# Rebalancing of the feed-forward filler against self-attention: source of the score maxima, per-step credits, and the buffer for the transposed tokens in the fp32 feed-forward branch

A Trainium2 kernel in Tile, reviewed for correctness before it was run.

## The reference

~~~python
import numpy as np
import jax
import jax.numpy as jnp
def _softmax(x, axis=-1):
    return jax.nn.softmax(x, axis=axis)
def _gelu(x):
    return jax.nn.gelu(x, approximate=True)
def _silu(x):
    return jax.nn.silu(x)
def _sigmoid(x):
    return jax.nn.sigmoid(x)
def _layernorm(x, axis=-1, eps=1e-05):
    m = jnp.mean(x, axis=axis, keepdims=True)
    v = jnp.var(x, axis=axis, keepdims=True)
    return (x - m) / jnp.sqrt(v + eps)
def _scatter_add(tgt, idx, src, axis=0):
    return tgt.at[idx].add(src)
def _segment_sum(src, seg, n):
    return jax.ops.segment_sum(src, seg, n)
kernel_name = 'mk_decoder_postln_d1_seqx_r4_8301c0'
def setup_inputs(seed: int=0):
    np.random.seed(seed)
    _w = jnp.asarray
    def _rec_inputs():
        import jax
        import jax.numpy as jnp
        _rk = jax.random.key(seed)
        x = -0.0002928 + 1 * jax.random.normal(jax.random.fold_in(_rk, 1), (2, 1024, 256), jnp.float32)
        _lenS = 1024 - jax.random.randint(jax.random.fold_in(_rk, 7), (2,), 0, max(1, 1024 // 4) + 1, jnp.int32)
        _lenS2 = 77 - jax.random.randint(jax.random.fold_in(_rk, 8), (2,), 0, max(1, 77 // 4) + 1, jnp.int32)
        _ctx_1024P = jax.random.normal(jax.random.fold_in(_rk, 11), (2, 16, 256), jnp.float32)
        _ctx_1024c = jax.random.dirichlet(jax.random.fold_in(_rk, 511), 0.3 * jnp.ones((16,), jnp.float32), (2, 77))
        _ctx_1024t = jnp.einsum('bsk,bkd->bsd', _ctx_1024c, _ctx_1024P)
        _ctx_1024t = _ctx_1024t * jax.lax.rsqrt(jnp.mean(jnp.square(_ctx_1024t)) + 1e-12) * 0.953939
        ctx_1024 = -1.39393e-06 + 0.999914 * (_ctx_1024t + 0.3 * jax.random.normal(jax.random.fold_in(_rk, 611), (2, 77, 256), jnp.float32))
        _validS = jnp.arange(1024)[None, :] < _lenS[:, None]
        _validS2 = jnp.arange(77)[None, :] < _lenS2[:, None]
        _causal = jnp.tril(jnp.ones((1024, 1024), dtype=bool))
        mask_SxS2_bf1 = jnp.ones((1024, 77), dtype=bool)
        return (x, ctx_1024, mask_SxS2_bf1)
    x, ctx_1024, mask_SxS2_bf1 = _rec_inputs()
    def _L0_attn_setup():
        import jax, jax.numpy as jnp
        import numpy as np
        N_HEAD = 16
        ROPE_BASE = 10000.0
        def _rotate_half(t):
            d = t.shape[-1] // 2
            return jnp.concatenate([-t[..., d:], t[..., :d]], axis=-1)
        def _rope_cos_sin(T, D, dtype):
            half = D // 2
            theta = 1.0 / ROPE_BASE ** (jnp.arange(half, dtype=dtype) / half)
            pos = jnp.arange(T, dtype=dtype)
            freqs = pos[:, None] * theta[None, :]
            cos = jnp.repeat(jnp.cos(freqs), 2, axis=-1)
            sin = jnp.repeat(jnp.sin(freqs), 2, axis=-1)
            return (cos, sin)
        key = jax.random.key(seed)
        k1, k2, k3 = jax.random.split(key, 3)
        B, T, C = (2, 512, 256)
        x = jax.random.normal(k1, (B, T, C), dtype=jnp.float32)
        w_qkv = jax.random.normal(k2, (C, 3 * C), dtype=jnp.float32) * C ** (-0.5)
        w_proj = jax.random.normal(k3, (C, C), dtype=jnp.float32) * C ** (-0.5)
        return {'x': x, 'w_qkv': w_qkv, 'w_proj': w_proj}
    _L0_attn_all = _L0_attn_setup()
    _L0_attn_in = {k: v for k, v in _L0_attn_all.items() if k in ('w_qkv', 'w_proj')}
    del _L0_attn_all
    def _L0_xattn_setup():
        import jax, jax.numpy as jnp
        import numpy as np
        D_MODEL = 256
        NUM_HEADS = 16
        HEAD_DIM = D_MODEL // NUM_HEADS
        BATCH = 2
        SEQ = 512
        key = jax.random.key(seed)
        ks = jax.random.split(key, 12)
        s = 1.0 / np.sqrt(D_MODEL)
        inp = {'pre_query': jax.random.normal(ks[0], (BATCH, SEQ, D_MODEL), jnp.float32), 'pre_key': jax.random.normal(ks[1], (BATCH, SEQ, D_MODEL), jnp.float32), 'pre_value': jax.random.normal(ks[2], (BATCH, SEQ, D_MODEL), jnp.float32), 'mask': jnp.ones((SEQ, SEQ), dtype=bool), 'Wq': jax.random.normal(ks[3], (D_MODEL, D_MODEL), jnp.float32) * s, 'bq': jax.random.normal(ks[4], (D_MODEL,), jnp.float32) * s, 'Wk': jax.random.normal(ks[5], (D_MODEL, D_MODEL), jnp.float32) * s, 'bk': jax.random.normal(ks[6], (D_MODEL,), jnp.float32) * s, 'Wv': jax.random.normal(ks[7], (D_MODEL, D_MODEL), jnp.float32) * s, 'bv': jax.random.normal(ks[8], (D_MODEL,), jnp.float32) * s, 'Wo': jax.random.normal(ks[9], (D_MODEL, D_MODEL), jnp.float32) * s, 'bo': jax.random.normal(ks[10], (D_MODEL,), jnp.float32) * s}
        return inp
    _L0_xattn_all = _L0_xattn_setup()
    _L0_xattn_in = {k: v for k, v in _L0_xattn_all.items() if k in ('Wq', 'bq', 'Wk', 'bk', 'Wv', 'bv', 'Wo', 'bo')}
    del _L0_xattn_all
    def _L0_ffn_setup():
        import jax, jax.numpy as jnp
        import numpy as np
        D_IN, D_HID = (256, 1024)
        def _ternary(key, shape):
            return jax.random.randint(key, shape, -1, 2).astype(jnp.float32)
        def _tlin(x, w, s):
            return jnp.einsum('bsi,oi->bso', x, w) * s
        key = jax.random.key(seed)
        ks = jax.random.split(key, 12)
        inv = lambda fan: 1.0 / np.sqrt(fan).astype(np.float32)
        return {'x': jax.random.normal(ks[0], (4, 512, D_IN), dtype=jnp.float32), 'w1_w': _ternary(ks[1], (D_HID, D_IN)), 'w1_s': jax.random.uniform(ks[2], (D_HID,), dtype=jnp.float32) * inv(D_IN), 'w2_w': _ternary(ks[3], (D_HID, D_IN)), 'w2_s': jax.random.uniform(ks[4], (D_HID,), dtype=jnp.float32) * inv(D_IN), 'h1_w': _ternary(ks[5], (D_HID, D_HID)), 'h1_s': jax.random.uniform(ks[6], (D_HID,), dtype=jnp.float32) * inv(D_HID), 'h2_w': _ternary(ks[7], (D_HID, D_HID)), 'h2_s': jax.random.uniform(ks[8], (D_HID,), dtype=jnp.float32) * inv(D_HID), 'w3_w': _ternary(ks[9], (D_IN, D_HID)), 'w3_s': jax.random.uniform(ks[10], (D_IN,), dtype=jnp.float32) * inv(D_HID)}
    _L0_ffn_all = _L0_ffn_setup()
    _L0_ffn_in = {k: v for k, v in _L0_ffn_all.items() if k in ('w1_w', 'w1_s', 'w2_w', 'w2_s', 'h1_w', 'h1_s', 'h2_w', 'h2_s', 'w3_w', 'w3_s')}
    del _L0_ffn_all
    return {'x': x, 'ctx_1024': ctx_1024, 'mask_SxS2_bf1': mask_SxS2_bf1, 'L0_attn_w_qkv': _L0_attn_in['w_qkv'], 'L0_attn_w_proj': _L0_attn_in['w_proj'], 'L0_xattn_Wq': _L0_xattn_in['Wq'], 'L0_xattn_bq': _L0_xattn_in['bq'], 'L0_xattn_Wk': _L0_xattn_in['Wk'], 'L0_xattn_bk': _L0_xattn_in['bk'], 'L0_xattn_Wv': _L0_xattn_in['Wv'], 'L0_xattn_bv': _L0_xattn_in['bv'], 'L0_xattn_Wo': _L0_xattn_in['Wo'], 'L0_xattn_bo': _L0_xattn_in['bo'], 'L0_ffn_w1_w': _L0_ffn_in['w1_w'], 'L0_ffn_w1_s': _L0_ffn_in['w1_s'], 'L0_ffn_w2_w': _L0_ffn_in['w2_w'], 'L0_ffn_w2_s': _L0_ffn_in['w2_s'], 'L0_ffn_h1_w': _L0_ffn_in['h1_w'], 'L0_ffn_h1_s': _L0_ffn_in['h1_s'], 'L0_ffn_h2_w': _L0_ffn_in['h2_w'], 'L0_ffn_h2_s': _L0_ffn_in['h2_s'], 'L0_ffn_w3_w': _L0_ffn_in['w3_w'], 'L0_ffn_w3_s': _L0_ffn_in['w3_s']}
def reference(x, ctx_1024, mask_SxS2_bf1, L0_attn_w_qkv, L0_attn_w_proj, L0_xattn_Wq, L0_xattn_bq, L0_xattn_Wk, L0_xattn_bk, L0_xattn_Wv, L0_xattn_bv, L0_xattn_Wo, L0_xattn_bo, L0_ffn_w1_w, L0_ffn_w1_s, L0_ffn_w2_w, L0_ffn_w2_s, L0_ffn_h1_w, L0_ffn_h1_s, L0_ffn_h2_w, L0_ffn_h2_s, L0_ffn_w3_w, L0_ffn_w3_s):
    import jax
    import jax.numpy as jnp
    def _L0_attn_ref(x, w_qkv, w_proj):
        import jax, jax.numpy as jnp
        import numpy as np
        N_HEAD = 16
        ROPE_BASE = 10000.0
        def _rotate_half(t):
            d = t.shape[-1] // 2
            return jnp.concatenate([-t[..., d:], t[..., :d]], axis=-1)
        def _rope_cos_sin(T, D, dtype):
            half = D // 2
            theta = 1.0 / ROPE_BASE ** (jnp.arange(half, dtype=dtype) / half)
            pos = jnp.arange(T, dtype=dtype)
            freqs = pos[:, None] * theta[None, :]
            cos = jnp.repeat(jnp.cos(freqs), 2, axis=-1)
            sin = jnp.repeat(jnp.sin(freqs), 2, axis=-1)
            return (cos, sin)
        B, T, C = x.shape
        H = N_HEAD
        D = C // H
        scale = D ** (-0.5)
        qkv = x @ w_qkv
        q, k, v = jnp.split(qkv, 3, axis=-1)
        to_heads = lambda t: t.reshape(B, T, H, D).transpose(0, 2, 1, 3)
        q, k, v = (to_heads(q), to_heads(k), to_heads(v))
        cos, sin = _rope_cos_sin(T, D, x.dtype)
        q = q * cos + _rotate_half(q) * sin
        k = k * cos + _rotate_half(k) * sin
        att = jnp.einsum('bhtd,bhsd->bhts', q, k) * scale
        causal = jnp.tril(jnp.ones((T, T), dtype=bool))
        att = jnp.where(causal, att, jnp.finfo(att.dtype).min)
        att = jax.nn.softmax(att, axis=-1)
        y = jnp.einsum('bhts,bhsd->bhtd', att, v)
        y = y.transpose(0, 2, 1, 3).reshape(B, T, C)
        return y @ w_proj
    def _L0_xattn_ref(pre_query, pre_key, pre_value, mask, Wq, bq, Wk, bk, Wv, bv, Wo, bo):
        import jax, jax.numpy as jnp
        import numpy as np
        D_MODEL = 256
        NUM_HEADS = 16
        HEAD_DIM = D_MODEL // NUM_HEADS
        BATCH = 2
        SEQ = 512
        b = pre_query.shape[0]
        q = (pre_query @ Wq.T + bq).reshape(b, -1, NUM_HEADS, HEAD_DIM)
        k = (pre_key @ Wk.T + bk).reshape(b, -1, NUM_HEADS, HEAD_DIM)
        v = (pre_value @ Wv.T + bv).reshape(b, -1, NUM_HEADS, HEAD_DIM)
        scores = jnp.einsum('blhd,bLhd->bhlL', q, k) / jnp.sqrt(jnp.float32(HEAD_DIM))
        scores = jnp.where(mask, scores, jnp.float32(-jnp.inf))
        attn = jax.nn.softmax(scores, axis=-1)
        out = jnp.einsum('bhlL,bLhd->blhd', attn, v).reshape(b, -1, D_MODEL)
        return out @ Wo.T + bo
    def _L0_ffn_ref(x, w1_w, w1_s, w2_w, w2_s, h1_w, h1_s, h2_w, h2_s, w3_w, w3_s):
        import jax, jax.numpy as jnp
        import numpy as np
        D_IN, D_HID = (256, 1024)
        def _ternary(key, shape):
            return jax.random.randint(key, shape, -1, 2).astype(jnp.float32)
        def _tlin(x, w, s):
            return jnp.einsum('bsi,oi->bso', x, w) * s
        h = jax.nn.silu(_tlin(x, w1_w, w1_s)) * _tlin(x, w2_w, w2_s)
        h = jax.nn.gelu(_tlin(h, h1_w, h1_s), approximate=False)
        h = jax.nn.gelu(_tlin(h, h2_w, h2_s), approximate=False)
        return _tlin(h, w3_w, w3_s)
    x = _layernorm(x + _L0_attn_ref(x, L0_attn_w_qkv, L0_attn_w_proj), axis=-1)
    x = _layernorm(x + _L0_xattn_ref(x, ctx_1024, ctx_1024, mask_SxS2_bf1, L0_xattn_Wq, L0_xattn_bq, L0_xattn_Wk, L0_xattn_bk, L0_xattn_Wv, L0_xattn_bv, L0_xattn_Wo, L0_xattn_bo), axis=-1)
    x = _layernorm(x + _L0_ffn_ref(x, L0_ffn_w1_w, L0_ffn_w1_s, L0_ffn_w2_w, L0_ffn_w2_s, L0_ffn_h1_w, L0_ffn_h1_s, L0_ffn_h2_w, L0_ffn_h2_s, L0_ffn_w3_w, L0_ffn_w3_s), axis=-1)
    return x
_drawn_inputs = setup_inputs
def setup_inputs(seed=0):
    import zlib
    import numpy as np
    out = dict(_drawn_inputs(seed))
    spreads = {}
    factors = {'L0_xattn_bq': 4.145,
     'L0_xattn_bk': 8.0,
     'L0_ffn_w1_w': 8.0,
     'L0_ffn_w1_s': 8.0,
     'L0_ffn_w2_w': 8.0,
     'L0_ffn_w2_s': 8.0,
     'L0_ffn_h1_w': 8.0,
     'L0_ffn_h1_s': 8.0,
     'L0_ffn_h2_w': 8.0,
     'L0_ffn_h2_s': 8.0,
     'L0_ffn_w3_w': 8.0,
     'L0_ffn_w3_s': 8.0}
    for name, (base, spread) in spreads.items():
        noise = np.random.default_rng([zlib.crc32(name.encode()), seed]).standard_normal(out[name].shape)
        drawn = base * np.exp(spread * noise) if base else spread * noise
        out[name] = jnp.asarray(drawn.astype(out[name].dtype))
    for name, factor in factors.items():
        out[name] = (out[name] * factor).astype(out[name].dtype)
    return out
~~~

## The kernel before

This version passed the check below.

~~~python
from contextlib import ExitStack, contextmanager
from types import SimpleNamespace
import concourse.bass as bass
import concourse.tile as tile
from concourse import mybir
from concourse._compat import with_exitstack
from concourse.masks import make_causal_mask, make_identity
F32 = mybir.dt.float32
BF16 = mybir.dt.bfloat16
U8 = mybir.dt.uint8
U16 = mybir.dt.uint16
I32 = mybir.dt.int32
AF = mybir.ActivationFunctionType
ALU = mybir.AluOpType
AX = mybir.AxisListType
PSUM = bass.MemoryType.PSUM
P = 128
B, T, C, L = 2, 1024, 256, 77
H, D = 16, 16
NG = 4
DV = D + 1
NT = T // P
KC = C // P
FF = 1024
FC = FF // P
KT = 4
KB = KT * P
CHUNKS = ((0, 0, 2), (0, 2, 2), (1, 0, 4), (0, 4, 4), (1, 4, 4))
SLICE = 1024
N12, NH, N3 = FC // 2, FC, 2
NEG = -3.0e38
EPS = 1e-5
@with_exitstack
def kernel_body(ctx: ExitStack, tc: tile.TileContext, a: dict, out: bass.AP):
    nc = tc.nc
    def pool(name, bufs=1, side="left", **kw):
        return ctx.enter_context(tc.tile_pool(name=name, bufs=bufs, side=side, **kw))
    const = pool("const")
    xpool = pool("x")
    wself = pool("wself")
    wcross = pool("wcross")
    keys = pool("keys")
    queries = pool("queries")
    pl = SimpleNamespace()
    @contextmanager
    def part():
        with ExitStack() as mine:
            for name, bufs in (("small", 4), ("work", 2), ("probs", 2)):
                setattr(pl, name, mine.enter_context(tc.tile_pool(name=name, bufs=bufs)))
            for name, bufs in (("ps_u", 1), ("ps_o", 1), ("ps_f", 3)):
                setattr(pl, name, mine.enter_context(tc.tile_pool(name=name, bufs=bufs, space=PSUM)))
            yield mine
    def behind(ins, other, reason):
        tc.add_manual_dep(
            ins,
            other.name,
            mybir.DependencyInfo(mybir.DependencyClass.NoSync, mybir.DependencyReason.DATA),
            reason=reason,
        )
    class Engine:
        strict = False
        def __init__(self, engine):
            self.engine, self.last = engine, None
        def __getattr__(self, name):
            def emit(*args, **kw):
                ins = getattr(self.engine, name)(*args, **kw).ins
                if self.strict and self.last is not None:
                    behind(ins, self.last, "the order of the program")
                self.last = ins
                return ins
            return emit
    pe, dve, act = (Engine(e) for e in (nc.tensor, nc.vector, nc.scalar))
    matmul, filling = pe.matmul, pe.matmul
    @contextmanager
    def in_order():
        for e in (pe, dve, act):
            e.last = None
        Engine.strict = True
        yield
        Engine.strict = False
    def tiled(calls):
        first = None
        for args, kw in calls:
            if first is None or Engine.strict:
                first = matmul(*args, **kw)
                continue
            with tc.high_priority():
                behind(matmul(*args, **kw), first, "one set")
    def bank(name="pm"):
        return pl.ps_f.tile([P, 512], F32, tag="f", name=name)
    def scores_bank(name="su"):
        return [pl.ps_u.tile([P, 2, 512], F32, tag=f"u{i}", name=name) for i in range(2)]
    ident = const.tile([P, P], F32, name="ident")
    make_identity(nc, ident)
    ident_h = const.tile([P, P], BF16, name="ident_h")
    make_identity(nc, ident_h)
    causal = const.tile([P, P], BF16, name="causal")
    make_causal_mask(nc, causal, mask_val=NEG)
    minus_half = const.tile([P, 4], F32, name="minus_half")
    nc.gpsimd.memset(minus_half, -0.5)
    residual = [xpool.tile([P, C], F32, name=f"x_{i}", tag=f"x_{i}") for i in range(3 * KT)]
    xs = {}
    for n, (b, t0, nt) in enumerate(CHUNKS):
        for i in range(nt):
            xs[b, t0 + i] = residual[(0, 2, 4, 8, 0)[n] + i]
    def load_x(b, t):
        nc.sync.dma_start(xs[b, t], a["x"][b, t * P : (t + 1) * P, :])
    load_x(0, 0)
    wqkv = wself.tile([P, KC, 3 * C], F32, name="wqkv")
    nc.scalar.dma_start(wqkv, a["w_qkv"].rearrange("(k p) n -> p k n", p=P))
    rope = wself.tile([P, 2, NT, 2, D], F32, name="rope")
    nc.sync.dma_start(rope, a["rope"])
    for t in range(1, KT):
        load_x(0, t)
    wproj = wself.tile([P, KC, C], F32, name="wproj")
    nc.sync.dma_start(wproj, a["w_proj"].rearrange("(k p) n -> p k n", p=P))
    qk_pads = []
    for i in range(2):
        pad = wself.tile([P, 2, H, 32], F32, name=f"qk_pad{i}")
        nc.gpsimd.memset(pad, 0.0)
        nc.gpsimd.memset(pad[:, 1, :, D : D + 1], -1.0)
        qk_pads.append(pad)
    m_pad, mx_pad = (wself.tile([P, H, 32], F32, name=name) for name in ("m_pad", "mx_pad"))
    for pad in (m_pad, mx_pad):
        nc.gpsimd.memset(pad, 0.0)
    wq = wcross.tile([P, KC, NG, P], F32, name="wq")
    wo = wcross.tile([P, KC, C], F32, name="wo")
    bq = wcross.tile([P, NG], F32, name="bq")
    bk = wcross.tile([P, NG], F32, name="bk")
    bo = wcross.tile([1, C], F32, name="bo")
    ones = wcross.tile([1, P], F32, name="ones")
    nc.gpsimd.memset(ones, 1.0)
    maskq = wcross.tile([P, NT, L], BF16, name="maskq")
    maskk = wcross.tile([P, T], BF16, name="maskk")
    nc.gpsimd.memset(maskk, NEG)
    sc = wcross.tile([P, 4, FC], F32, name="sc")
    s3 = wcross.tile([P, C], F32, name="s3")
    kx = [wcross.tile([P, NG, P], F32, name=f"kx_{b}") for b in range(B)]
    vx = [wcross.tile([P, H * DV + 16], F32, name=f"vx_{b}") for b in range(B)]
    def values_of(v, h):
        return v[..., h * DV : h * DV + 32]
    def heads_of(v):
        return v[..., : H * DV].rearrange("p (h d) -> p h d", h=H)
    def cross_keys():
        with ExitStack() as first:
            wkv = first.enter_context(tc.tile_pool(name="wkv", bufs=1))
            ctx_sb = wkv.tile([L, B, C], F32, name="ctx_sb")
            nc.sync.dma_start(ctx_sb, a["ctx"].rearrange("b l c -> l b c"))
            wk = wkv.tile([P, KC, NG, P], F32, name="wk")
            nc.sync.dma_start(wk, a["wkT"].rearrange("(k p) (g n) -> p k g n", p=P, g=NG))
            wv = wkv.tile([P, KC, C], F32, name="wv")
            nc.sync.dma_start(wv, a["wvT"].rearrange("(k p) n -> p k n", p=P))
            bv = wkv.tile([1, C], F32, name="bv")
            for w, name in ((bk, "bk"), (bv, "bv"), (bq, "bq"), (bo, "bo")):
                nc.sync.dma_start(w, a[name])
            mask_u8 = wkv.tile([P, NT, L], U8, name="mask_u8")
            nc.sync.dma_start(mask_u8, a["mask"].rearrange("(t p) l -> p t l", p=P))
            maskT_u8 = wkv.tile([L, T], U8, name="maskT_u8")
            nc.sync.dma_start(maskT_u8, a["maskT"])
            nc.sync.dma_start(wq, a["wqT"].rearrange("(k p) (g n) -> p k g n", p=P, g=NG))
            nc.sync.dma_start(wo, a["woT"].rearrange("(k p) n -> p k n", p=P))
            dve.tensor_scalar(maskq, mask_u8, 1.0, -NEG, ALU.subtract, ALU.mult)
            dve.tensor_scalar(maskk[:L], maskT_u8, 1.0, -NEG, ALU.subtract, ALU.mult)
            dve.tensor_scalar(bq, bq, 0.25, None, ALU.mult)
            for b in range(B):
                ct = wkv.tile([P, KC, L], F32, name=f"ctxT_{b}")
                pt = bank("pt")
                for k in range(KC):
                    pe.transpose(pt[:, k * L : (k + 1) * L], ctx_sb[:, b, k * P : (k + 1) * P], ident[:L, :L])
                dve.tensor_copy(ct, pt[:, : KC * L].rearrange("p (k l) -> p k l", k=KC))
                yield 1
                nc.gpsimd.memset(kx[b], 0.0)
                pm = bank()
                for g in range(NG):
                    for k in range(KC):
                        matmul(
                            pm[:, g * P : g * P + L], wk[:, k, g, :], ct[:, k, :], start=(k == 0), stop=(k == KC - 1)
                        )
                for g in range(NG):
                    act.activation(kx[b][:, g, :L], pm[:, g * P : g * P + L], AF.Identity, bias=bk[:, g : g + 1])
                yield 1
                nc.gpsimd.memset(vx[b], 1.0)
                pm = bank()
                for k in range(KC):
                    matmul(pm[:L, :C], ct[:, k, :], wv[:, k, :], start=(k == 0), stop=False)
                matmul(pm[:L, :C], ones[:, :L], bv, start=False, stop=True)
                act.copy(heads_of(vx[b])[:L, :, :D], pm[:L, :C].rearrange("p (h d) -> p h d", h=H))
                yield 1
    def add_residual(xt, ps, mv):
        dve.tensor_tensor(xt, ps, xt, ALU.add)
        stats = pl.small.tile([P, 6], F32, tag="stats", name="stats")
        dve.bn_stats(stats, xt)
        dve.bn_aggr(mv, stats)
    def normalize(tiles, mv):
        rstd = pl.small.tile([P, len(tiles)], F32, tag="rstd", name="rstd")
        nc.gpsimd.tensor_scalar(rstd, mv[:, :, 1], EPS, None, ALU.add)
        nc.gpsimd.tensor_tensor(rstd, rstd, minus_half[:, : len(tiles)], ALU.pow)
        for i, xt in enumerate(tiles):
            dve.tensor_scalar(xt, xt, mv[:, i, 0:1], rstd[:, i : i + 1], ALU.subtract, ALU.mult)
    def transposed_tokens(b, t0, n, name="xTc"):
        xT = pl.work.tile([P, KC, n * P], F32, tag=name, name=name, bufs=1)
        for k in range(KC):
            pt = bank("pt")
            for i in range(n):
                pe.transpose(pt[:, i * P : (i + 1) * P], xs[b, t0 + i][:, k * P : (k + 1) * P], ident)
            dve.tensor_copy(xT[:, k, :], pt[:, : n * P])
            yield 0.12 * n
        return xT
    def skewed(n, *stages):
        for t in range(n + len(stages) - 1):
            for s, stage in enumerate(stages):
                if 0 <= t - s < n:
                    yield stage(t - s)
    def turned_maxima(pad):
        pt = bank("pt")
        for g in range(NG):
            pe.transpose(pt[:, g * P : (g + 1) * P], pad[:, 4 * g : 4 * g + 4, :].rearrange("p h d -> p (h d)"), ident)
        return pt
    def add_maxima(pt, q, cols):
        dve.tensor_tensor(q[:, :, cols], pt.rearrange("p (g n) -> p g n", g=NG), q[:, :, cols], ALU.add)
    def finish(b, t0, n, osb, w, bias):
        ys, yTs = {}, {}
        mv = pl.small.tile([P, n, 2], F32, tag="mv", name="mv")
        def divided(i):
            pt = bank("pt")
            for g in range(NG):
                pe.transpose(pt[:, g * P : (g + 1) * P], osb[:, g, i * P : (i + 1) * P], ident)
            pov = pt.rearrange("p (h d) -> p h d", h=H)
            rec = pl.small.tile([P, H, 1], F32, tag="rec", name="rec")
            dve.reciprocal(rec, pov[:, :, D : D + 1])
            ys[i] = pl.work.tile([P, C], F32, tag="y", name="y")
            dve.tensor_tensor(
                ys[i].rearrange("p (h d) -> p h d", h=H), pov[:, :, :D], rec.to_broadcast([P, H, D]), ALU.mult
            )
            return 0.5
        def turned(i):
            pt = bank("pt")
            for k in range(KC):
                pe.transpose(pt[:, k * P : (k + 1) * P], ys[i][:, k * P : (k + 1) * P], ident)
            yTs[i] = pl.work.tile([P, KC, P], F32, tag="yT", name="yT")
            act.copy(yTs[i], pt[:, : KC * P].rearrange("p (k n) -> p k n", k=KC))
            return 0.4
        def projected(i):
            pm = bank()
            for k in range(KC):
                matmul(pm[:, :C], yTs[i][:, k, :], w[:, k, :], start=(k == 0), stop=(bias is None and k == KC - 1))
            if bias is not None:
                matmul(pm[:, :C], ones, bias, start=False, stop=True)
            add_residual(xs[b, t0 + i], pm[:, :C], mv[:, i, :])
            return 0.4
        yield from skewed(n, divided, turned, projected)
        normalize([xs[b, t0 + i] for i in range(n)], mv)
        yield 3
    kTs = [keys.tile([P, NG, KB], F32, name=f"kT{i}") for i in range(3)]
    vs = [keys.tile([P, KT, H * DV + 16], F32, name=f"v{i}") for i in range(3)]
    for t in vs:
        nc.gpsimd.memset(t, 1.0)
    kT, v = ({(0, 0): t[0], (1, 0): t[1], (0, 1): t[2], (1, 1): t[2]} for t in (kTs, vs))
    qs = [queries.tile([P, NG, KB], F32, name=f"q{i}") for i in range(2)]
    turn = [0]
    def sooner_first():
        x = turn[0]
        return 2 * x, 2 * x + 1, 2 - 2 * x, 3 - 2 * x
    def exponentials(su, cols):
        n = cols.stop - cols.start
        halves = [pl.probs.tile([P, 2, n], F32, tag=f"pr{i}", name=f"pr{i}") for i in range(2)]
        turn[0] = 1 - turn[0]
        x, y = turn[0], 1 - turn[0]
        dve.tensor_copy(halves[y], su[y][:, :, cols])
        act.activation(halves[x], su[x][:, :, cols], AF.Exp)
        act.activation(halves[y], halves[y], AF.Exp)
        return halves
    def largest(to, su, groups, r):
        first, other = (t[:, :, : groups * r].rearrange("p j (g r) -> p j g r", g=groups) for t in su)
        if starving[0]:
            aside = pl.probs.tile([P, 2, KB], F32, tag="pr1", name="aside")[:, :, : groups * r]
            aside = aside.rearrange("p j (g r) -> p j g r", g=groups)
            act.copy(aside, other)
            other = aside
        dve.tensor_reduce(to[:, :2], first, AX.X, ALU.max)
        dve.tensor_reduce(to[:, 2:], other, AX.X, ALU.max)
    starving = [True]
    phase = [""]
    def project(b, t0, n, q):
        kb = t0 // KT
        half = D // 2
        xTs = {}
        def turned_tokens(i):
            pt = bank("pt")
            for k in range(KC):
                pe.transpose(pt[:, k * P : (k + 1) * P], xs[b, t0 + i][:, k * P : (k + 1) * P], ident)
            xTs[i] = pl.work.tile([P, KC, P], F32, tag="xT", name="xT")
            act.copy(xTs[i], pt[:, : KC * P].rearrange("p (k n) -> p k n", k=KC))
            return 0.3
        def queries_and_keys(i):
            t, pad = t0 + i, qk_pads[i % 2]
            pq = bank("pq")
            for k in range(KC):
                matmul(pq, xTs[i][:, k, :], wqkv[:, k, : 2 * C], start=(k == 0), stop=(k == KC - 1))
            qk4 = pq.rearrange("p (s h d) -> p s h d", s=2, h=H)
            turned = pl.work.tile([P, 2, H, D], F32, tag="turned", name="turned", bufs=1)
            for lo, hi in ((0, half), (half, 0)):
                dve.tensor_tensor(
                    turned[:, :, :, lo : lo + half],
                    qk4[:, :, :, hi : hi + half],
                    rope[:, 1, t, :, lo : lo + half].unsqueeze(2).to_broadcast([P, 2, H, half]),
                    ALU.mult,
                )
            dve.tensor_tensor(
                pad[:, :, :, :D], qk4, rope[:, 0, t].unsqueeze(2).to_broadcast([P, 2, H, D]), ALU.mult
            )
            add = nc.gpsimd if b or t0 else dve
            add.tensor_tensor(pad[:, :, :, :D], pad[:, :, :, :D], turned, ALU.add)
            return 0.3
        def its_values(i):
            pv = bank("pv")
            for k in range(KC):
                matmul(pv[:, :C], xTs[i][:, k, :], wqkv[:, k, 2 * C :], start=(k == 0), stop=(k == KC - 1))
            act.copy(heads_of(v[b, kb][:, (t0 + i) % KT])[:, :, :D], pv[:, :C].rearrange("p (h d) -> p h d", h=H))
            return 0.3
        def padded(s):
            def of_tile(i):
                pt = bank("pt")
                for g in range(NG):
                    pe.transpose(
                        pt[:, g * P : (g + 1) * P],
                        qk_pads[i % 2][:, s, 4 * g : 4 * g + 4, :].rearrange("p h d -> p (h d)"),
                        ident,
                    )
                pt = pt.rearrange("p (g n) -> p g n", g=NG)
                if s:
                    at = (t0 + i) % KT
                    act.copy(kT[b, kb][:, :, at * P : (at + 1) * P], pt)
                else:
                    dve.tensor_copy(q[:, :, i * P : (i + 1) * P], pt)
                return 0.3
            return of_tile
        def both(*stages):
            return lambda i: sum(stage(i) for stage in stages)
        yield from skewed(n, turned_tokens, both(queries_and_keys, its_values), both(padded(0), padded(1)))
    def spans_of(t):
        kb, i = divmod(t, KT)
        spans = [(kk, 0, KB) for kk in range(kb)]
        if i:
            spans.append((kb, 0, i * P))
        return spans + [(kb, i * P, (i + 1) * P)]
    def maxima(b, t0, n, q):
        late = None
        for i in range(n):
            cols = slice(i * P, (i + 1) * P)
            spans = spans_of(t0 + i)
            part = pl.small.tile([P, len(spans), NG, 4], F32, tag="part", name="part")
            for m, (kk, c0, c1) in enumerate(spans):
                diagonal = m == len(spans) - 1
                r = c1 - c0
                gs = 512 // r
                for g0 in range(0, NG, gs):
                    gm = min(gs, NG - g0)
                    su = scores_bank()
                    calls = []
                    if diagonal:
                        for j in range(4):
                            to = su[j // 2][:, j % 2, :].rearrange("p (g n) -> p g n", g=NG)
                            mask = causal.unsqueeze(1).to_broadcast([P, NG, P])
                            calls.append(((to, ident_h, mask), dict(start=True, stop=False)))
                    for gi in range(gm):
                        for j in range(4):
                            rows = slice(32 * j, 32 * j + 32)
                            calls.append(
                                (
                                    (
                                        su[j // 2][:, j % 2, gi * r : (gi + 1) * r],
                                        q[rows, g0 + gi, cols],
                                        kT[b, kk][rows, g0 + gi, c0:c1],
                                    ),
                                    dict(start=not diagonal, stop=(not diagonal or gi == gm - 1)),
                                )
                            )
                    tiled(calls)
                    turned = turned_maxima(m_pad) if late else None
                    largest(part[:, m, g0 : g0 + gm, :].rearrange("p g j -> p j g"), su, gm, r)
                    if late:
                        add_maxima(turned, q, late)
                        late = None
                    phase[0] = "maxima"
                    yield (1.6 if starving[0] else 2.6) * gm * r / KB
            dve.tensor_reduce(m_pad[:, :, D], part.rearrange("p n g j -> p (g j) n"), AX.X, ALU.max)
            late = cols
            phase[0] = "maxima"
            yield 0.3 if i < n - 1 else 1.6
        add_maxima(turned_maxima(m_pad), q, late)
        yield 1.2
    def weights_and_values(n, steps, q, fill):
        late, po = None, [None]
        def weigh(g, first, last, pr, heads, q0):
            if first:
                po[0] = pl.ps_o.tile([P, n * P], F32, tag="o", name="po")
            tiled(
                ((po[0][32 * j : 32 * j + 32, q0:], heads(j), pr[j // 2][:, j % 2]), dict(start=first, stop=last))
                for j in range(4)
            )
            if last:
                dve.tensor_copy(q[:, g, :], po[0])
        for m, (g, first, last, scores, weights, heads, q0) in enumerate(steps):
            su = scores_bank()
            tiled(scores(su))
            pr = weights(su)
            if late:
                weigh(*late)
            late = (g, first, last, pr, heads, q0)
            phase[0] = "values"
            yield m % 2 * 2 * fill
        weigh(*late)
        phase[0] = ""
        yield 0.8
    def values(b, t0, n, q):
        nk = t0 + n
        def step(g, k):
            q0 = max(0, k - t0) * P
            at = k % KT
            def scores(su):
                for j in sooner_first():
                    rows = slice(32 * j, 32 * j + 32)
                    key = kT[b, k // KT][rows, g, at * P : (at + 1) * P]
                    yield (su[j // 2][:, j % 2, q0 : n * P], key, q[rows, g, q0:]), dict(start=True, stop=True)
            def weights(su):
                pr = exponentials(su, slice(q0, n * P))
                if k >= t0:
                    for half in (pr[turn[0]], pr[1 - turn[0]]):
                        nc.gpsimd.affine_select(
                            out=half[:, :, :P],
                            in_=half[:, :, :P],
                            compare_op=ALU.is_ge,
                            fill=0.0,
                            base=0,
                            pattern=[[0, 2], [1, P]],
                            channel_multiplier=-1,
                        )
                return pr
            def heads(j):
                return values_of(v[b, k // KT][:, at], 4 * g + j)
            return g, k == 0, k == nk - 1, scores, weights, heads, q0
        yield from weights_and_values(n, [step(g, k) for g in range(NG) for k in range(nk)], q, 0.43)
    def cross(b, t0, n, qx):
        x1T = yield from transposed_tokens(b, t0, n)
        for g in range(NG):
            pm = bank()
            for k in range(KC):
                matmul(pm[:, : n * P], wq[:, k, g, :], x1T[:, k, :], start=(k == 0), stop=(k == KC - 1))
            act.activation(qx[:, g, :], pm[:, : n * P], AF.Identity, bias=bq[:, g : g + 1], scale=0.25)
            yield 0.2
        late = None
        for i in range(n):
            cols = slice(i * P, (i + 1) * P)
            su = scores_bank()
            calls = []
            for j in range(4):
                to = su[j // 2][:, j % 2, : NG * L].rearrange("p (g l) -> p g l", g=NG)
                mask = maskq[:, t0 + i, :].unsqueeze(1).to_broadcast([P, NG, L])
                calls.append(((to, ident_h, mask), dict(start=True, stop=False)))
            for g in range(NG):
                for j in range(4):
                    rows = slice(32 * j, 32 * j + 32)
                    calls.append(
                        (
                            (su[j // 2][:, j % 2, g * L : (g + 1) * L], qx[rows, g, cols], kx[b][rows, g, :L]),
                            dict(start=False, stop=(g == NG - 1)),
                        )
                    )
            tiled(calls)
            turned = turned_maxima(mx_pad) if late else None
            top = pl.small.tile([P, NG, 4], F32, tag="top", name="top")
            largest(top.rearrange("p g j -> p j g"), su, NG, L)
            if late:
                add_maxima(turned, qx, late)
            dve.tensor_scalar(mx_pad[:, :, D], top.rearrange("p g j -> p (g j)"), NEG / 3, None, ALU.max)
            late = cols
            phase[0] = "maxima"
            yield 1.6
        add_maxima(turned_maxima(mx_pad), qx, late)
        yield 0.8
        def step(g):
            def scores(su):
                mask = maskk[:, t0 * P : (t0 + n) * P]
                for j in sooner_first():
                    yield (su[j // 2][:, j % 2, : n * P], ident_h, mask), dict(start=True, stop=False)
                for j in sooner_first():
                    rows = slice(32 * j, 32 * j + 32)
                    yield (su[j // 2][:, j % 2, : n * P], kx[b][rows, g, :], qx[rows, g, :]), dict(start=False, stop=True)
            def weights(su):
                return exponentials(su, slice(0, n * P))
            return g, True, True, scores, weights, lambda j: values_of(vx[b], 4 * g + j), 0
        yield from weights_and_values(n, [step(g) for g in range(NG)], qx, 0.4)
        yield from finish(b, t0, n, qx, wo, bo)
    def slices_of(w, dtype):
        for i in range(N12 + 2 * NH + N3):
            t = pl.wffn.tile([P, SLICE], dtype, tag="wf", name="wf")
            nc.sync.dma_start(t, w[i])
            yield t
    def gated(pg, pu, hid, f):
        gate = pl.acts.tile(list(pg.shape), F32, tag="gate", name="gate", bufs=2)
        act.activation(gate, pg, AF.Silu, scale=sc[:, 0, f : f + 1])
        dve.scalar_tensor_tensor(hid[:, f, :], pu, sc[:, 1, f : f + 1], gate, ALU.mult, ALU.mult)
    deferred = []
    def later(steps, do):
        if not attending[0]:
            do()
            return
        deferred.append([steps, do])
    def stepped():
        for entry in deferred:
            entry[0] -= 1
        extra = 0.0
        while deferred and deferred[0][0] <= 0:
            extra += deferred.pop(0)[1]() or 0.0
        return extra
    attending = [False]
    def evicted(pf, nxt, s, f):
        if phase[0] == "maxima":
            act.activation(nxt[:, f, :], pf, AF.Identity, scale=sc[:, s, f : f + 1])
        else:
            dve.tensor_scalar(nxt[:, f, :], pf, sc[:, s, f : f + 1], None, ALU.mult)
    def hidden(pf, nxt, s, f, alone):
        if alone:
            act.activation(nxt[:, f, :], pf, AF.Gelu, scale=sc[:, s, f : f + 1])
            return
        dve.tensor_scalar(nxt[:, f, :], pf, sc[:, s, f : f + 1], None, ALU.mult)
        if f % 4 == 3:
            act.activation(nxt[:, f - 3 : f + 1, :], nxt[:, f - 3 : f + 1, :], AF.Gelu)
    def summed(pf, xt, mv):
        o = pl.acts.tile([P, C], F32, tag="o", name="o")
        dve.tensor_tensor(o, pf[:, :C], s3, ALU.mult)
        add_residual(xt, o, mv)
    def written(b, t0, n, mv):
        normalize([xs[b, t0 + i] for i in range(n)], mv)
        for i in range(n):
            nc.sync.dma_start(out[b, (t0 + i) * P : (t0 + i + 1) * P, :], xs[b, t0 + i])
        written_out.add((b, t0))
    def feed_forward(b, t0, n, alone):
        slices = slices_of(a["wf"], F32)
        x2T = yield from transposed_tokens(b, t0, n)
        hid = pl.acts.tile([P, FC, n * P], F32, tag="hid", name="hid")
        for f in range(FC):
            if f % 2 == 0:
                w = next(slices).rearrange("p (f s k n) -> p f s k n", f=2, s=2, k=KC)
            pg, pu = (bank(name)[:, : n * P] for name in ("pg", "pu"))
            for s, ps in ((0, pg), (1, pu)):
                for k in range(KC):
                    filling(ps, w[:, f % 2, s, k, :], x2T[:, k, :], start=(k == 0), stop=(k == KC - 1))
                if s:
                    gated(pg, pu, hid, f)
                yield 0.43 * n
        for s in (2, 3):
            nxt = pl.acts.tile([P, FC, n * P], F32, tag="hid" if s == 3 else "mid", name="nxt")
            for f in range(FC):
                w = next(slices).rearrange("p (k n) -> p k n", k=FC)
                pf = bank("pf")[:, : n * P]
                for k in range(FC):
                    filling(pf, w[:, k, :], hid[:, k, :], start=(k == 0), stop=(k == FC - 1))
                    if k % 2:
                        yield 0.43 * n
                hidden(pf, nxt, s, f, alone)
            hid = nxt
        w3 = [next(slices).rearrange("p (k n) -> p k n", n=C) for _ in range(N3)]
        per = FC // N3
        mv = pl.small.tile([P, n, 2], F32, tag="mv", name="mv")
        for i in range(n):
            pf = bank("pf")
            for k in range(FC):
                filling(
                    pf[:, :C],
                    hid[:, k, i * P : (i + 1) * P],
                    w3[k // per][:, k % per, :],
                    start=(k == 0),
                    stop=(k == FC - 1),
                )
            summed(pf, xs[b, t0 + i], mv[:, i, :])
            yield 3.44
        written(b, t0, n, mv)
    def word_halves(x):
        both = x.bitcast(BF16).rearrange("p k (n two) -> p k n two", two=2)
        return both[..., 1], both[..., 0]
    def planes_of(x, mid):
        upper, lower = word_halves(x)
        return upper, mid, lower
    def split(x, mid, k, spare=False):
        upper, lower = word_halves(x)
        left = pl.acts.tile([P, 1, x.shape[-1]], F32, tag="left", name="left", bufs=2)
        sub = nc.gpsimd if spare else dve
        sub.tensor_tensor(left[:, 0, :], x[:, k, :], upper[:, k, :], ALU.subtract)
        left_upper = word_halves(left)[0][:, 0, :]
        if phase[0] == "values":
            nc.gpsimd.tensor_copy(mid[:, k, :], left_upper)
            dve.tensor_tensor(lower[:, k, :], left[:, 0, :], left_upper, ALU.subtract)
        else:
            act.copy(mid[:, k, :], left_upper)
            nc.gpsimd.tensor_tensor(lower[:, k, :], left[:, 0, :], left_upper, ALU.subtract)
    def planes_summed(sums, K, step, early):
        runs = [[(p, k) for k in range(early) for p in range(3)]] if early else []
        if len(sums) > 1:
            runs += [[(p, k) for k in range(early, K)] for p in range(3)]
        else:
            runs += [[(p, k) for k in range(early, K) for p in range(3)]]
        for r, products in enumerate(runs):
            while deferred and early and r == 1:
                yield None
            for ps, operands in sums:
                for m, (p, k) in enumerate(products):
                    filling(
                        ps,
                        *operands(p, k),
                        start=(r == 0 and m == 0),
                        stop=(r == len(runs) - 1 and m == len(products) - 1),
                    )
                    if m % 2:
                        yield 2 * step
    prepared, through, behind_gate = {}, set(), []
    def prepare(b, t0, n):
        x2T = yield from transposed_tokens(b, t0, n, "x2T")
        xmid = pl.acts.tile([P, KC, n * P], BF16, tag="xmid", name="xmid")
        for k in range(KC):
            split(x2T, xmid, k)
        prepared[b, t0] = planes_of(x2T, xmid)
        yield 1.5
    def feed_forward_exact(b, t0, n, alone):
        slices = slices_of(wh, BF16)
        N = n * P
        step = 0.215 * n / KT
        if (b, t0) not in prepared:
            yield from prepare(b, t0, n)
        planes = prepared[b, t0]
        def layer(name):
            x = pl.acts.tile([P, FC, N], F32, tag=name, name=name)
            mid = pl.acts.tile([P, FC, N], BF16, tag=name + "m", name=name + "m")
            return x, mid
        def batch(x, mid, f0):
            def activated():
                act.activation(x[:, f0 : f0 + 4, :], x[:, f0 : f0 + 4, :], AF.Gelu)
                return 2.7 if phase[0] == "values" else 0.0
            def in_parts(f):
                def do():
                    split(x, mid, f)
                    split(x, mid, f + 1)
                return do
            if phase[0] == "maxima":
                activated()
                wait = 1
            else:
                later(1, activated)
                wait = 2
            later(wait, in_parts(f0))
            later(wait + (phase[0] == "maxima"), in_parts(f0 + 2))
        def weighted_by(w, planes):
            return lambda p, k: (w[:, k, :], planes[p][:, k, :])
        hid, mid = layer("hid")
        for f in range(FC):
            if f % 2 == 0:
                w = next(slices).rearrange("p (f s k n) -> p f s k n", f=2, s=2, k=KC)
            pg, pu = (bank(name)[:, :N] for name in ("pg", "pu"))
            sums = [(ps, weighted_by(w[:, f % 2, s], planes)) for s, ps in ((0, pg), (1, pu))]
            for group in [sums] if f == 0 else [[x] for x in sums]:
                yield from planes_summed(group, KC, step, 0)
            gated(pg, pu, hid, f)
            if f:
                split(hid, mid, f - 1, phase[0] == "maxima")
            if f == 1 and behind_gate:
                behind_gate.pop()()
        split(hid, mid, FC - 1)
        through.add((b, t0))
        early = 6
        for s in (2, 3):
            planes = planes_of(hid, mid)
            nxt, nmid = layer("hid" if s == 3 else "mid")
            for f0 in (0, 2, 3, 4, 5, 6, 7):
                fs = (0, 1) if f0 == 0 else (f0,)
                sums = []
                for f in fs:
                    w = next(slices).rearrange("p (k n) -> p k n", k=FC)
                    sums.append((bank("pf")[:, :N], weighted_by(w, planes)))
                yield from planes_summed(sums, FC, step, early if f0 == 0 else 0)
                for f, (pf, _) in zip(fs, sums):
                    if alone:
                        hidden(pf, nxt, s, f, alone)
                        split(nxt, nmid, f)
                        continue
                    evicted(pf, nxt, s, f)
                    if f % 4 == 3:
                        batch(nxt, nmid, f - 3)
            early = 6 if alone else 4
            hid, mid = nxt, nmid
        planes = planes_of(hid, mid)
        w3 = [next(slices).rearrange("p (k n) -> p k n", n=C) for _ in range(N3)]
        per = FC // N3
        mv = pl.small.tile([P, n, 2], F32, tag="mv", name="mv")
        def of_tokens(i):
            cols = slice(i * P, (i + 1) * P)
            return lambda p, k: (planes[p][:, k, cols], w3[k // per][:, k % per, :])
        for i0 in (0, *range(2, n)):
            tiles = (0, 1) if i0 == 0 else (i0,)
            sums = [(bank("pf")[:, :C], of_tokens(i)) for i in tiles]
            yield from planes_summed(sums, FC, 0.107, early if i0 == 0 else 0)
            for i, (pf, _) in zip(tiles, sums):
                summed(pf, xs[b, t0 + i], mv[:, i, :])
        if alone:
            written(b, t0, n, mv)
        else:
            behind_gate.append(lambda: written(b, t0, n, mv))
    def survey(flag):
        with ExitStack() as first:
            raw = first.enter_context(tc.tile_pool(name="raw", bufs=3))
            seen = raw.tile([P, N12 + 2 * NH + N3], F32, name="seen", bufs=1)
            for i in range(N12 + 2 * NH + N3):
                w = raw.tile([P, SLICE], F32, tag="w", name="w")
                nc.sync.dma_start(w, a["wf"][i])
                low = w.bitcast(U16).rearrange("p (n two) -> p n two", two=2)[..., 0]
                nc.vector.tensor_reduce(seen[:, i : i + 1], low, AX.X, ALU.max)
                h = raw.tile([P, SLICE], BF16, tag="h", name="h")
                nc.scalar.copy(h, w.bitcast(BF16).rearrange("p (n two) -> p n two", two=2)[..., 1])
                nc.sync.dma_start(wh[i], h)
                yield 1
            most = raw.tile([P, 1], F32, name="most", bufs=1)
            nc.vector.tensor_reduce(most, seen, AX.X, ALU.max)
            pm = bank()
            matmul(pm[:1, :1], most, all_ones, start=True, stop=True)
            nc.vector.tensor_scalar(flag, pm[:1, :1], 0.0, None, ALU.is_gt)
            yield 1
    def chain(*parts):
        for g in parts:
            yield from g
    def together(*streams):
        live = [[g, pace, 0.0] for g, pace in streams]
        while live:
            s = min(live, key=lambda s: s[2] / s[1])
            try:
                step = next(s[0])
                s[2] += step
                yield step
            except StopIteration:
                live.remove(s)
    def beside(work, filler):
        attending[0] = True
        credit = 0.0
        for step in work:
            credit += step + stepped()
            while credit > 0:
                took = next(filler, None)
                starving[0] = took is None
                credit -= took or credit
            yield step
        attending[0] = starving[0] = False
        while deferred:
            stepped()
        yield from filler
    def run(g):
        for _ in g:
            pass
    attended, written_out, exactly = set(), set(), [False]
    def queries_of(n):
        return qs[n % 2][:, :, : CHUNKS[n][2] * P]
    def start(n):
        yield from project(*CHUNKS[n], queries_of(n))
    def top(n):
        yield from maxima(*CHUNKS[n], queries_of(n))
    def load(n):
        b, t0, nt = CHUNKS[n]
        for t in range(t0, t0 + nt):
            load_x(b, t)
    def weighted(n):
        if n == 3:
            assert {(0, 0), (0, 2)} <= written_out
            load(4)
        yield from values(*CHUNKS[n], queries_of(n))
    def rest(n):
        yield from finish(*CHUNKS[n], queries_of(n), wproj, None)
        yield from cross(*CHUNKS[n], queries_of(n))
        if exactly[0] and CHUNKS[n - 1][:2] in through:
            yield from prepare(*CHUNKS[n])
        attended.add(n)
    def fed(n, forward):
        while n not in attended:
            yield None
        yield from forward(*CHUNKS[n], n == len(CHUNKS) - 1)
    def attention():
        for n in (2, 3):
            load(n)
        for i, name in enumerate(("w1_s", "w2_s", "h1_s", "h2_s")):
            nc.sync.dma_start(sc[:, i, :], a[name])
        nc.sync.dma_start(s3, a["w3_s"].partition_broadcast(P))
        yield from together((rest(0), 1.0), (start(1), 0.2))
    wh = ctx.enter_context(tc.tile_pool(name="wh", bufs=1, space=bass.MemoryType.DRAM)).tile(
        [N12 + 2 * NH + N3, P, SLICE], BF16, name="wh"
    )
    flag = wcross.tile([1, 1], I32, name="flag")
    all_ones = const.tile([P, 1], F32, name="all_ones")
    nc.gpsimd.memset(all_ones, 1.0)
    with part():
        run(start(0))
        run(together((chain(top(0), weighted(0), cross_keys(), attention()), 1.0), (survey(flag), 0.8)))
    other_weights = nc.values_load(flag, min_val=0, max_val=1)
    def beside_each_other(forward, wbufs):
        starving[0] = True
        attended.clear()
        attended.add(0)
        written_out.clear()
        exactly[0] = forward is feed_forward_exact
        with part() as mine, in_order():
            pl.wffn = mine.enter_context(tc.tile_pool(name="wffn", bufs=wbufs))
            pl.acts = mine.enter_context(tc.tile_pool(name="acts", bufs=1))
            last = len(CHUNKS) - 1
            parts = [top(1)]
            for n in range(1, last):
                parts += [weighted(n), together((rest(n), 1.0), (chain(start(n + 1), top(n + 1)), 0.6))]
            parts += [weighted(last), rest(last)]
            run(beside(chain(*parts), chain(*(fed(n, forward) for n in range(last + 1)))))
    with tc.If(other_weights == 0) as exact:
        beside_each_other(feed_forward_exact, 4)
    with exact.Else():
        beside_each_other(feed_forward, 4)
def _rope_tables():
    import numpy as np
    half = D // 2
    theta = (1.0 / np.float32(10000.0) ** (np.arange(half, dtype=np.float32) / np.float32(half))).astype(np.float32)
    freqs = np.arange(T, dtype=np.float32)[:, None] * theta[None, :]
    cos = np.repeat(np.cos(freqs), 2, axis=-1)
    sin = np.repeat(np.sin(freqs), 2, axis=-1)
    sin[:, :half] *= -1.0
    both = np.stack([cos, sin]).astype(np.float32).reshape(2, NT, P, D).transpose(2, 0, 1, 3)
    scale = np.float32(D ** (-0.5))
    return np.stack([both * scale, both], axis=3)
def _padded_heads(w, after=0.0):
    import numpy as np
    w = w.reshape(*w.shape[:-1], H, D)
    padded = np.zeros((*w.shape[:-1], 32), w.dtype)
    padded[..., :D] = w
    padded[..., D] = after
    return padded.reshape(*w.shape[:-2], H * 32)
def _slices(i):
    import numpy as np
    def tiles(w):
        w = w.reshape(w.shape[0] // P, P, w.shape[1] // P, P)
        return w.transpose(0, 3, 2, 1)
    w12 = np.stack([tiles(i["L0_ffn_w1_w"]), tiles(i["L0_ffn_w2_w"])], axis=2)
    w12 = w12.reshape(N12, 2, P, 2 * KC * P).transpose(0, 2, 1, 3).reshape(N12, P, SLICE)
    h = [tiles(i[f"L0_ffn_{n}_w"]).reshape(NH, P, SLICE) for n in ("h1", "h2")]
    w3 = i["L0_ffn_w3_w"].T.reshape(N3, FC // N3, P, C).transpose(0, 2, 1, 3).reshape(N3, P, SLICE)
    return np.concatenate([w12, *h, w3])
def kernel(**inputs):
    import numpy as np
    import concourse.bacc as bacc
    from concourse.bass_utils import run_bass_kernel_spmd
    i = {k: np.asarray(v) for k, v in inputs.items()}
    given = {
        "x": i["x"],
        "ctx": i["ctx_1024"],
        "mask": i["mask_SxS2_bf1"].view(np.uint8),
        "maskT": i["mask_SxS2_bf1"].view(np.uint8).T,
        "rope": _rope_tables(),
        "w_qkv": i["L0_attn_w_qkv"],
        "w_proj": i["L0_attn_w_proj"],
        "wqT": _padded_heads(i["L0_xattn_Wq"].T),
        "wkT": _padded_heads(i["L0_xattn_Wk"].T),
        "wvT": i["L0_xattn_Wv"].T,
        "woT": i["L0_xattn_Wo"].T,
        "bq": _padded_heads(i["L0_xattn_bq"]).reshape(NG, P).T,
        "bk": _padded_heads(i["L0_xattn_bk"], -1.0).reshape(NG, P).T,
        "bv": i["L0_xattn_bv"].reshape(1, C),
        "bo": i["L0_xattn_bo"].reshape(1, C),
        "wf": _slices(i),
        "w1_s": i["L0_ffn_w1_s"].reshape(FC, P).T,
        "w2_s": i["L0_ffn_w2_s"].reshape(FC, P).T,
        "h1_s": i["L0_ffn_h1_s"].reshape(FC, P).T,
        "h2_s": i["L0_ffn_h2_s"].reshape(FC, P).T,
        "w3_s": i["L0_ffn_w3_s"],
    }
    nc = bacc.Bacc("TRN2", target_bir_lowering=False, num_devices=1)
    arrays, aps = {}, {}
    for name, v in given.items():
        v = np.ascontiguousarray(v)
        arrays[f"in_{name}_dram"] = v
        aps[name] = nc.dram_tensor(
            f"in_{name}_dram", v.shape, mybir.dt.from_np(v.dtype), kind="ExternalInput"
        ).ap()
    out = nc.dram_tensor("out_0_dram", (B, T, C), F32, kind="ExternalOutput").ap()
    with tile.TileContext(nc) as tc:
        kernel_body(tc, aps, out)
    r = run_bass_kernel_spmd(nc, [arrays], core_ids=[0])
    return r.results[0]["out_0_dram"]
~~~

## The change

The kernel interleaves attention for one chunk of tokens with the feed-forward network of an earlier chunk, metering the feed-forward matmuls by credits that each attention step yields. This change retunes that metering. In the ordered part, VectorE always reduces both score halves straight from PSUM, the maxima steps hand out less filler, and the short value passes (at most four key tiles) hand out none. The fp32 feed-forward gets its own buffer for its transposed tokens, so it no longer shares one with cross-attention.

~~~diff
--- before.py
+++ after.py
@@ -271,9 +271,9 @@
         act.activation(halves[y], halves[y], AF.Exp)
         return halves
     def largest(to, su, groups, r):
         first, other = (t[:, :, : groups * r].rearrange("p j (g r) -> p j g r", g=groups) for t in su)
-        if starving[0]:
+        if not Engine.strict:
             aside = pl.probs.tile([P, 2, KB], F32, tag="pr1", name="aside")[:, :, : groups * r]
             aside = aside.rearrange("p j (g r) -> p j g r", g=groups)
             act.copy(aside, other)
             other = aside
@@ -382,9 +382,9 @@
                     if late:
                         add_maxima(turned, q, late)
                         late = None
                     phase[0] = "maxima"
-                    yield (1.6 if starving[0] else 2.6) * gm * r / KB
+                    yield (1.6 if starving[0] else 2.2) * gm * r / KB
             dve.tensor_reduce(m_pad[:, :, D], part.rearrange("p n g j -> p (g j) n"), AX.X, ALU.max)
             late = cols
             phase[0] = "maxima"
             yield 0.3 if i < n - 1 else 1.6
@@ -439,9 +439,9 @@
                 return pr
             def heads(j):
                 return values_of(v[b, k // KT][:, at], 4 * g + j)
             return g, k == 0, k == nk - 1, scores, weights, heads, q0
-        yield from weights_and_values(n, [step(g, k) for g in range(NG) for k in range(nk)], q, 0.43)
+        yield from weights_and_values(n, [step(g, k) for g in range(NG) for k in range(nk)], q, 0.43 * (nk > KT))
     def cross(b, t0, n, qx):
         x1T = yield from transposed_tokens(b, t0, n)
         for g in range(NG):
             pm = bank()
@@ -537,9 +537,9 @@
             nc.sync.dma_start(out[b, (t0 + i) * P : (t0 + i + 1) * P, :], xs[b, t0 + i])
         written_out.add((b, t0))
     def feed_forward(b, t0, n, alone):
         slices = slices_of(a["wf"], F32)
-        x2T = yield from transposed_tokens(b, t0, n)
+        x2T = yield from transposed_tokens(b, t0, n, "x2T")
         hid = pl.acts.tile([P, FC, n * P], F32, tag="hid", name="hid")
         for f in range(FC):
             if f % 2 == 0:
                 w = next(slices).rearrange("p (f s k n) -> p f s k n", f=2, s=2, k=KC)
~~~

## The check

The check is the build for the chip, then a run in the instruction-level simulator with its race detector on. The run must end, and the outputs must be finite and agree with the reference within bounds. The ways it can end:

A. it passes
B. a data race: two accesses to the same memory (SBUF, PSUM or DRAM) that nothing orders, a PSUM bank conflict among them
C. a semaphore race: a wait that different increments can meet, or an increment or clear that is not ordered with a wait and can change what the wait sees
D. deadlock or hang: instructions wait on each other for ever, whether the build finds the cycle, the simulator stops, or the run times out
E. NaN or inf turns up in an output or on the way
F. wrong values: finite, but they differ from the reference by more than the check allows
G. a read of memory that was never written or still holds another tile's data, or an access out of bounds
H. the build refuses the kernel: no space, an operand or instruction that the hardware rules do not allow, or a check of the builder such as low-precision accumulation
I. the chip stops the program with an error

## The review, before the run

In the strict part, PE, DVE and ACT follow trace order. The credit changes therefore move trace positions, and a fault would show as a failed trace-time assert, a slot still held by later code, or a read traced before its producer.

**The assert in `weighted(3)`.** `assert {(0, 0), (0, 2)} <= written_out` needs enough filler to have been traced.
- Credit before `weighted(3)` in the fp32 branch: `top(1)` gives 17.9 (its first step is still 1.6). The two short value passes now give only 0.8 each. `rest(1)` plus `start(2)`/`top(2)` gives 18.88 + 31.7. `rest(2)` plus `start(3)`/`top(3)` gives 27.76 + 66.9. The total is about 164.7.
- A two-tile fp32 feed-forward costs 0.48 + 13.76 + 55.04 + 6.88 = 76.2, so two cost 152.3. The margin is about 12, thin but positive.
- Chunk 1 is attended near credit 49 and chunk 2 near 115, both before the filler wants them, so no credit is lost to `yield None`.
- In the exact branch, chunk 1 is written at gate `f == 1` of chunk 2. That needs about 58.7 + 56.7 + 5.2 = 121 out of about 169. The four waits on `deferred` cost a few steps each, perhaps 25 in all. After `rest(2)` ends, `top(3)` still holds about 49. The assert holds.

**Slot of the transposed tokens.** With the new pacing, the fp32 gate of chunk 1 runs at about credit 76–90, while `cross(2)` writes its `xTc` near 83. With one shared tag at `bufs=1` that would be a slot deadlock. `transposed_tokens(b, t0, n, "x2T")` separates them: cross alone uses `xTc`, and the filler alone uses `x2T` in this branch. In the exact branch, the early `prepare` is still guarded by `CHUNKS[n - 1][:2] in through`.

**SBUF space.** `x2T` adds 4 KiB per partition to the fp32 branch. That branch's `acts` and `wffn` take about 37 + 16 KiB, against about 59 + 8 KiB in the exact branch, which already carries `x2T` and fits.

**`largest`.** In the first part `starving[0]` was always True and `Engine.strict` is False, so nothing changes there. In the strict part the `aside` copy disappears. Direct PSUM reduction of both halves was already the path when the filler ran, with the same views. Each `tensor_reduce` has one PSUM input. `pr1` loses a user; the value pipeline holds at most two of its two buffers.

**Deferred GELU and splits.** The next layer's early run reads k < 4 before waiting for `deferred`. Batch 0 is queued at f = 3 and drains within two work steps. Four more sums (10.3 credit at n = 2) lie between. Two steps hand out at most about 6, and the change only lowers that. A zero-credit value step still calls `stepped()`, so the queue keeps moving and no stall is endless.

**PSUM.** There are 4 + 1 + 3 = 8 banks. The filler holds at most two `f` banks across yields; every work use of an `f` bank is complete before its yield. `su` is written and read between yields.

**Other shared tags.** `mv` has four slots; a pending feed-forward one coexists with one from `finish`. `y`, `yT` and `xT` peak at two of two. Weight slices peak at two of four.

**Reused tensors.** `load(4)` overwrites the residual tiles of chunks 0 and 1 only behind the assert. `kTs[2]` and `vs[2]` are rewritten by `start(4)` after `values` of chunk 3 is fully traced. `qs` alternates by chunk parity.

**Numerics and races.** The maxima are the same whichever engine path delivers them. Evicting on ACT or DVE gives the same scaling. Tile generates the semaphores from the traced accesses, and none is written by hand here.

**End of work.** `beside` flushes `deferred` and then drains the filler. `behind_gate` of chunk 3 is popped by chunk 4's gate.

Least trust: the 12-credit margin of the assert in the fp32 branch, which is traced even though the data selects the exact branch.

A 91%, B 1%, C 0.5%, D 3%, E 0.5%, F 1.5%, G 0.5%, H 1.5%, I 0.5%

Forecast: A.

## The result

The version passed the check. It also gave the right result on a Trainium2 chip.

## An earlier try

An earlier version of this change deadlocked:

~~~text
DeadlockException: Deadlock detected!
Tile xTc_15000 (needed by I-15006, InstTensorCopy from kernel.py::66) is waiting for a slot of tag 'xTc' (without tag= or offset=, a tile's tag is its name) of pool 'work' (bufs=1); all of that tag's slots are held by xTc_14476.
Tile wf_15399 (needed by I-15400, InstDMACopy from kernel.py::498) is waiting for a slot of tag 'wf' (without tag= or offset=, a tile's tag is its name) of pool 'wffn' (bufs=4); all of that tag's slots are held by wf_15060, wf_15219, wf_15360, wf_15387.
If the tiles on a line above must be live at the same time, raise bufs= for their tag or give some of them another tag.
  line 884, in kernel: with tile.TileContext(nc) as tc:
~~~

From that version to this one:

~~~diff
--- before.py
+++ after.py
@@ -272,7 +272,7 @@
         return halves
     def largest(to, su, groups, r):
         first, other = (t[:, :, : groups * r].rearrange("p j (g r) -> p j g r", g=groups) for t in su)
-        if starving[0]:
+        if not Engine.strict:
             aside = pl.probs.tile([P, 2, KB], F32, tag="pr1", name="aside")[:, :, : groups * r]
             aside = aside.rearrange("p j (g r) -> p j g r", g=groups)
             act.copy(aside, other)
@@ -383,7 +383,7 @@
                         add_maxima(turned, q, late)
                         late = None
                     phase[0] = "maxima"
-                    yield (1.6 if starving[0] else 2.6) * gm * r / KB
+                    yield (1.6 if starving[0] else 2.2) * gm * r / KB
             dve.tensor_reduce(m_pad[:, :, D], part.rearrange("p n g j -> p (g j) n"), AX.X, ALU.max)
             late = cols
             phase[0] = "maxima"
@@ -538,7 +538,7 @@
         written_out.add((b, t0))
     def feed_forward(b, t0, n, alone):
         slices = slices_of(a["wf"], F32)
-        x2T = yield from transposed_tokens(b, t0, n)
+        x2T = yield from transposed_tokens(b, t0, n, "x2T")
         hid = pl.acts.tile([P, FC, n * P], F32, tag="hid", name="hid")
         for f in range(FC):
             if f % 2 == 0:
~~~

## Which parts matter

Each of these was run through the same check:

- the change without its part at lines 275 to 275 (from `if starving[0]:`) of the kernel before: passed the check
- the change without its part at lines 386 to 386 (from `yield (1.6 if starving[0] else 2.6) * gm * r / KB`) of the kernel before: passed the check
- the change without its part at lines 443 to 443 (from `yield from weights_and_values(n, [step(g, k) for g in range(NG) for k `) of the kernel before: passed the check

## Why

The change retimes a trace-time schedule. Two things had to survive: the slot of the transposed tokens, and the assert in `weighted(3)`.

**The slot.** Before the change, cross-attention and the fp32 `feed_forward` both took `xTc`, which has `bufs=1` in `work`. That held only because their lifetimes never overlapped. The earlier try kept this sharing and only removed the filler of the short value passes. It deadlocked on exactly this tag.

In code order the holder, `xTc_14476`, comes before the waiter, `xTc_15000`. The exact branch uses `xTc` in `cross` alone, so the clash lies in the fp32 branch. The numbers 15000 to 15006 fit one tile, one bank, four transposes and the copy, so the waiter belongs to a four-tile chunk. `wf_15387` to `wf_15399` is 12 numbers. That fits one hidden-layer slice (slice, load, bank, eight matmuls, eviction) and not a gate slice, which takes 20. A feed-forward that had just begun would show gate slices there. So the waiter is read as `cross` and the holder as the filler's copy, still needed by its gate.

The credits, by count, place the clash in the last chunk:
- The feed-forwards of chunks 0, 1 and 2 cost 76.2 + 76.2 + 152.3, so the gate steps of chunk 3 are traced from about 306 to 331.
- In the kernel before, `cross(4)` reaches its copy near 338, after that gate.
- In the earlier try it reaches it near 324, 13.8 credits sooner, after 11 of the 16 gate steps. Counting numbers on from that copy, the last gate slice falls on 15060 and the first hidden slice on 15219, as printed.
- In this version `cross(4)` reaches its copy near 297, before the feed-forward of chunk 3 begins, but `cross(2)` reaches its copy near 84, inside the gate of chunk 1 (about 77 to 90). In the earlier try `cross(2)` got there near 90, just after the last gate step of chunk 1 was traced.

The copy waits for gate matmuls traced after it. In strict order, later VectorE work, such as the eviction in `gated`, and the TensorE reads of `x1T` stand behind that copy. Which edge closes the cycle is not printed. `wf_15399` reads as a consequence: the four held slices belong to matmuls that cannot run.

**The cure.** `transposed_tokens(b, t0, n, "x2T")` gives the filler its own slot. The run without the part at line 386 differs from the earlier try only in the condition in `largest` and in this tag, and it passed. So the 2.2 was not the cure. The condition touches a copy into `pr1` and yields no credit, so by reading the tag is what matters. This version without `x2T` alone was not run.

**The assert.** `assert {(0, 0), (0, 2)} <= written_out` is checked while the kernel is built, in both branches, and it held. By count the fp32 branch has about 164.7 credits against 152.3 needed. The maxima before that point hold 42 units of the factor 2.2, beside a first unit at 1.6. A factor under about 1.9 would use up the margin and stop the build (not run).

**`largest`.** In the first part the `aside` copy stays, because strict order is off there. In the strict part both halves come straight from PSUM, each reduction with a single PSUM input. The run without this part also passed, so it is not needed for correctness.

**The zero-credit value steps.** `beside` still calls `stepped()` on each, so deferred splits keep moving. The run without this part passed too.

**Not settled.** The drawn feed-forward weights are small integers times 8, so their low halves are zero and the data selects the exact branch. The fp32 branch is built, but its numbers are not exercised by these inputs. The margin of 12 credits is arithmetic and no run measures it. Whether the change saves time is not shown.

## On a chip

The version gave the right result on a Trainium2 chip, so the simulator pass was borne out for these inputs. By the code, that run takes the exact branch; nothing shown tests the fp32 branch's numbers on a chip, or the speed that the new pacing aims at.

## The review in hindsight

The forecast was right. The step that decided it was the slot count: "the fp32 gate of chunk 1 runs at about credit 76–90, while `cross(2)` writes its `xTc` near 83", followed by "With one shared tag at `bufs=1` that would be a slot deadlock." The earlier try, which lacked the separate tag, deadlocked on `xTc`. By the printed numbers that deadlock was at `cross(4)`, against the gate of chunk 3. The review counted the slot at `cross(2)` alone, which is where this version's pacing makes the two overlap.

The assert was also worked out with numbers in place of trust, and it held in every variant that passed.

One real gap: the review named the assert as the place of least trust "even though the data selects the exact branch", but did not draw the other conclusion. A pass leaves the fp32 branch's values untested.

## What to carry to other kernels

When a change alters how much filler is traced beside other work, recompute the lifetimes of every single-slot tag that both streams use. Under strict engine order an overlap can be a deadlock, even if no line touching that tile was edited. Count it in both branches of a data-dependent `If`, because the build must schedule the branch that the data never takes. Where progress is guarded by an assert at build time, sum the credits against the cost and note how far a factor may fall.
